# A change to a kernel

A Trainium2 kernel in raw Bass. Each change is traced through the code before it is run; then its result is given, and at the end why.

## The inputs

From the reference program:

~~~python
kernel_name = 'mk_seq_preln_d2_jaxref_r4_2d83eb'
~~~

The reference program's inputs, by name, type and shape:

~~~text
L0_attn_x: float32 [2, 1024, 512]
L0_attn_Wq: float32 [16, 512, 32]
L0_attn_bq: float32 [16, 32]
L0_attn_Wk: float32 [16, 512, 32]
L0_attn_bk: float32 [16, 32]
L0_attn_Wv: float32 [16, 512, 32]
L0_attn_bv: float32 [16, 32]
L0_attn_Wo: float32 [512, 512]
L0_attn_bo: float32 [512]
L0_ffn_gate_w: float32 [32, 512]
L0_ffn_w_gate_proj: float32 [32, 192, 512]
L0_ffn_w_up_proj: float32 [32, 192, 512]
L0_ffn_w_down_proj: float32 [32, 512, 192]
L1_attn_w_in: float32 [2048, 512]
L1_attn_w_param: float32 [2064, 512]
L1_attn_w_out: float32 [512, 1024]
L1_ffn_lut: float32 [16]
L1_ffn_gate_idx: int32 [1376, 512]
L1_ffn_up_idx: int32 [1376, 512]
L1_ffn_down_idx: int32 [512, 1376]
~~~

## The kernel

This version passes the check below. Parts that the changes do not touch are left out, as marked.

~~~python
import math
import concourse.bass as bass
from concourse import mybir
from collections import namedtuple
from contextlib import ExitStack
F32 = mybir.dt.float32
I32 = mybir.dt.int32
ALU = mybir.AluOpType
ACT = mybir.ActivationFunctionType
AX = mybir.AxisListType
P = 128
N_TOK = 2048
D = 512
KD = D // P
TILES = N_TOK // P
GROUP = 512
GROUPS = N_TOK // GROUP
# ... lines 18 to 26 left out
BATCH = 2
T = N_TOK // BATCH
# ... lines 29 to 31 left out
def semaphores(ctx, nc):
    taken = []
# ... lines 34 to 38 left out
    def sem(name):
        taken.append(nc.alloc_semaphore(name))
        return taken[-1]
# ... lines 42 to 46 left out
def load_tokens(nc, x_in, x_res, ident):
    x_loaded = [nc.alloc_semaphore(f"x_loaded{q}") for q in range(QUARTERS)]
    with ExitStack() as ctx:
        ident_zeroed = ctx.enter_context(nc.semaphore("ident_zeroed"))
        block = ctx.enter_context(nc.Block())
        @block.sync
        def _(sp):
            load_quarter(sp, x_in, x_res, 0, x_loaded[0])
        @block.gpsimd
        def _(pool):
            pool.memset(ident[:, :], 0.0).then_inc(ident_zeroed, 1)
            pool.wait_ge(ident_zeroed, 1)
            pool.affine_select(out=ident[:, :], in_=ident[:, :], compare_op=ALU.not_equal, fill=1.0,
                               base=0, pattern=[[-1, P]], channel_multiplier=1)
# ... lines 61 to 64 left out
SUM_W = N_TOK // (P // HEADS)
# ... lines 66 to 81 left out
def attention(nc, block, sem, x_in, x_res, x_loaded, ident, w, b_qk, b_v, wo, bo, w_raw, w_split):
    qk = {n: nc.dram_tensor(f"{n}_parts", (HEADS, 2, DH, 2 * BATCH + 1, GROUP), F32).ap()[:, :, :, :2 * BATCH, :].rearrange("h a d (s b) t -> h a d s b t", s=2) for n in "qk"}
    with ExitStack() as ctx:
        v_rows = ctx.enter_context(nc.sbuf_tensor("v_rows", [P, TILES, D], F32))
        yT = nc.dram_tensor("yT", (HEADS, DH, N_TOK), F32).ap()
        all_sums = nc.dram_tensor("prob_sums", (HEADS, N_TOK), F32).ap()
        HALF, HB = T // 2, TB // 2
        sems = norm_and_project(nc, block, sem, x_in, x_res, x_loaded, ident, w, b_qk, b_v, bo, qk, v_rows)
        sb = lambda n, s, dt=F32: ctx.enter_context(nc.sbuf_tensor(n, s, dt))
# ... lines 91 to 109 left out
        attended = Attended(yT, all_sums, wo_hi, wo_lo, wo_split, in_chunk, in_head, of_head, y, y_hi, y_lo, of_chunk, raw_wo[:, 0, :SUM_W], raw_wo[:, 0, SUM_W:],
# ... lines 111 to 117 left out
def norm_and_project(nc, block, sem, x_in, x_res, x_loaded, ident, w, b_qk, b_v, bo, qk, v_rows):
    MT = 2 * D // P
    HT = P // DH
    PS = 4
    BUFS = 3
    XB = 2
    SUB = GROUP // P
# ... lines 125 to 133 left out
    with ExitStack() as ctx:
        sb = lambda n, s, dt=F32: ctx.enter_context(nc.sbuf_tensor(n, s, dt))
        x_hi, x_lo = sb("a_x_hi", [P, GROUPS, KD, GROUP], F32R), sb("a_x_lo", [P, GROUPS, KD, GROUP], F32R)
        w_hi, w_lo = sb("w_qkv_hi", [P, KD, 3 * D], F32R), sb("w_qkv_lo", [P, KD, 3 * D], F32R)
        stats, mv, xn = sb("a_ln_stats", [P, TILES, 6]), sb("a_ln_mv", [P, TILES, 2]), sb("a_ln_xn", [P, XB, D])
# ... lines 139 to 143 left out
        ps = [ctx.enter_context(nc.psum_tensor(f"qk_ps{i}", [P, GROUP], F32)) for i in range(PS)]
        ps_v = [ctx.enter_context(nc.psum_tensor(f"v_ps{i}", [P, D], F32)) for i in range(2)]
        stats_done, aggregated, var_done, std_done, rstd_done, xn_ready, transposed, x_hi_done, x_lo_done, w_hi_done, w_lo_done = [
# ... lines 147 to 149 left out
        bias_o_loaded, bias_loaded, product, hi_done, lo_done, v_product, v_added = (
# ... lines 151 to 163 left out
        def _(sp):
            def load_w(c):
                for n in range(c * KD, (c + 1) * KD):
                    col, k = PIECES[n]
                    if n >= STAGES:
                        sp.wait_ge(w_lo_done, n - STAGES + 1)
                    sp.dma_start(stage[n % STAGES][:, :], w[k * P:(k + 1) * P, col * D:(col + 1) * D]).then_inc(w_loaded[n % STAGES], 16)
            def load_x(q):
                load_quarter(sp, x_in, x_res, q, x_loaded[q])
            load_w(0)
            load_x(1)
            sp.dma_start(bias[:, :], b_qk).then_inc(bias_loaded, 16)
            sp.dma_start(bias_v[:, :], b_v.partition_broadcast(P)).then_inc(bias_loaded, 16)
            load_x(2)
            load_w(1)
            load_x(3)
            load_w(2)
            sp.dma_start(bias_o[:, :], bo.partition_broadcast(P)).then_inc(bias_o_loaded, 16)
            for n in range(FIRST_HEADS):
                store_hi(sp, n)
        @block.gpsimd
        def _(pool):
            def split_w(n):
                pool.wait_ge(w_hi_done, n + 1)
                nc.gpsimd.tensor_tensor(part_of(w_lo, n), stage[n % STAGES][:, :], part_of(w_hi, n).bitcast(F32), ALU.subtract).then_inc(w_lo_done, 1)
            for n in range(2 * KD):
                split_w(n)
            for n in range(len(STEPS)):
                pool.wait_ge(lo_done, n + 1)
                pool.dma_start(home(n, 1), lo[:, n % BUFS, :].bitcast(F32)).then_inc(lo_stored[n % BUFS], 16)
                if n < KD:
                    split_w(2 * KD + n)
        @block.tensor
        def _(pe):
# ... lines 198 to 204 left out
            def project(n):
# ... lines 206 to 214 left out
                terms = [(k, a, x) for k in range(KD) for a, x in ((w_hi, x_hi), (w_lo, x_hi), (w_hi, x_lo))]
# ... lines 216 to 218 left out
            def values(t):
# ... lines 220 to 223 left out
                terms = [(k, x, a) for k in range(KD) for x, a in ((x_hi, w_hi), (x_lo, w_hi), (x_hi, w_lo))]
# ... lines 225 to 345 left out
def attend(nc, block, sem, projected, own, qk, v_rows, yT, all_sums, w_raw, w_split, raw, parts_of, wo, wo_hi, wo_lo, wo_split, q_st, k_st,
           v_pair, probs, y_st, raw_wo, neg_max, both_max, max_cols, ident, ident_r, ident_bf, mask, mask_T, marks, warm):
    E = 2
    BODIES = HEADS // E
    HALF = T // 2
# ... lines 351 to 361 left out
    BUFS = 3
# ... lines 363 to 368 left out
    with ExitStack() as ctx:
        (raw_gu, raw_dn), (gu_parts, dn_parts) = raw, parts_of
        pb = lambda n, w: ctx.enter_context(nc.psum_tensor(n, [P, w], F32))
# ... lines 372 to 375 left out
        masked, ones_made, consts, k_marked, rows_done, max_done, joined, parts_done, turned, shift_ready, cols_done, exp_done, v_ready, pv_done, turns_begun, warmed = [
# ... lines 377 to 385 left out
        after = lambda it, e: (it, e + 1) if e + 1 < E else (it + 1, 0)
        before = lambda it, e: (it, e - 1) if e > 0 else (it - 1, E - 1)
        @block.gpsimd
        def _(pool):
# ... lines 390 to 428 left out
            def split_down(it, e, x, final):
                u = unit(it, e)
                p = u * 2 + x
                hi, lo, rest = dn_parts[:, :D], dn_parts[:, D:2 * D], dn_parts[:, 2 * D:]
# ... lines 433 to 481 left out
        def _(sp):
# ... lines 483 to 493 left out
            def store_y(u, half):
                sp.wait_ge(y_done, u * 2 + half + 2)
                cols = slice(half * HALF, (half + 1) * HALF)
                for a in range(BATCH):
                    toks = slice(a * T + half * HALF, a * T + (half + 1) * HALF)
# ... lines 499 to 564 left out
        def _(pe):
            pe.sem_inc(pv_done, BATCH * RING)
            pe.sem_inc(max_done, BUFS)
            def rows(it, e, n):
                a, tb, c, w = ROWS[n]
                ps = ps_r[n % BUFS]
# ... lines 571 to 596 left out
            def columns(it, e, j, a):
                u = unit(it, e)
                s, t0, width = CHUNKS[j]
                ps = ps_c[(j * BATCH + a) % BUFS]
# ... lines 601 to 709 left out
        def _(dve):
# ... lines 711 to 726 left out
            def parts(it, e, half):
# ... lines 728 to 739 left out
                with nc.allow_low_precision(reason="one difference, rounded once to the type that the products read"):
                    nc.vector.tensor_reduce(of_batch[:, :, :, 1], pairs, AX.X, ALU.add).then_inc(parts_done, 1)
            def evacuate(it, e, half):
                u = unit(it, e)
                toks = slice(half * HALF, (half + 1) * HALF)
                dve.wait_ge(pv_done, u * PER_UNIT + (PER_UNIT if half else 8) + BATCH * RING)
                dve.wait_ge(y_stored[half], (u + 1) * 64)
                nc.vector.tensor_copy(y_st[:, toks], ps_y[:, :]).then_inc(y_done, 1)
# ... lines 748 to 774 left out
            def mark_rows():
# ... lines 776 to 778 left out
                nc.vector.tensor_reduce(own.in_chunk[:, :], rows.rearrange("p h a -> p a h"), AX.X, ALU.add).then_inc(own.marked, 1)
                nc.vector.tensor_reduce(own.in_head[:, :], rows, AX.X, ALU.add).then_inc(own.marked, 1)
                dve.wait_ge(own.marked, 2)
                nc.vector.tensor_copy(own.of_head[:, :].rearrange("p (h d) -> p h d", d=DH), own.in_head[:, :].unsqueeze(2).to_broadcast([P, HEADS, DH])).then_inc(own.marked, 1)
# ... lines 783 to 786 left out
            def low_early(k):
                dve.wait_ge(own.hi_done, k + 1)
                nc.vector.tensor_tensor(own.y_lo[k], ps_r[k][:, :], own.y_hi[k].bitcast(F32), ALU.subtract).then_inc(own.lo_done, 1)
            maxima(0, 0, 0, N_LOW)
            parts(0, 0, 0)
            maxima(0, 0, N_LOW, PER_UNIT)
            parts(0, 0, 1)
# ... lines 794 to 801 stand in the diff
    HT = P // DH
    Y_BUFS, BUFS, OUTS = len(attended.y), EARLY, 5
    LAST = GROUPS - 1
    of_tile = lambda i: ORDER[i // SUB] * SUB + i % SUB
    early_rows, late_rows = slice(0, EARLY_ROWS), slice(EARLY_ROWS, P)
    yT, all_sums, wo_hi, wo_lo, of_head, y, y_hi, y_lo, of_chunk = [
        t for t in (attended.yT, attended.all_sums, attended.wo_hi, attended.wo_lo, attended.of_head, attended.y, attended.y_hi, attended.y_lo, attended.of_chunk)]
    loaded, sums_loaded, inverted, spread, chunk_taken, y_ready, hi_done, lo_done = [
        t for t in (attended.loaded, attended.sums_loaded, attended.inverted, attended.spread, attended.chunk_taken, attended.y_ready, attended.hi_done, attended.lo_done)]
    with ExitStack() as ctx:
        sb = lambda n, s: ctx.enter_context(nc.sbuf_tensor("m_ln_" + n, s, F32))
        stats, mv, stage = sb("stats", [P, TILES, 6]), sb("mv", [P, TILES, 2]), sb("stage", [P, KD, EXPERTS])
        var_eps, std, rstd, shift = [sb(n, [P, TILES]) for n in ("var_eps", "std", "rstd", "shift")]
# ... lines 815 to 820 stand in the diff
                                       "hi_done", "lo_done", "rows_stored")]
        gw_loaded, gw_hi_done, gw_lo_done = sem("gw_loaded"), sem("gw_hi_done"), sem("gw_lo_done")
        of_group = lambda g: slice(g * SUB, (g + 1) * SUB)
        toks = lambda i: slice(i * P, (i + 1) * P)
        @block.sync
        def _(sp):
            sp.dma_start(attended.sums_b[late_rows, :], all_sums[EARLY_HEADS:, :].rearrange("h (a t) -> (h a) t", t=SUM_W)).then_inc(sums_loaded[2], 16)
            for n, (q, k) in list(enumerate(STEPS))[Y_BUFS:]:
                g = ORDER[q]
                sp.wait_ge(y_ready, n - Y_BUFS + 1)
                heads = yT[k * HT:(k + 1) * HT, :, g * GROUP:(g + 1) * GROUP].rearrange("h d t -> (h d) t")
                sp.dma_start(y[n % Y_BUFS], heads).then_inc(loaded[n % Y_BUFS], 16)
                if n == Y_BUFS:
# ... lines 834 to 840 stand in the diff
                g, k = STEPS[n]
                if n >= BUFS:
                    pe.wait_ge(lo_done, n - BUFS + 1)
                rows = early_rows if k < EARLY else late_rows
# ... lines 845 to 851 left out
            def project_tile(n, s):
                g, k = STEPS[n]
                i = g * SUB + s
                if k == 0 and i >= OUTS:
                    pe.wait_ge(added, i - OUTS + 1)
                for m, (yt, w) in enumerate([(y_hi, wo_hi), (y_lo, wo_hi), (y_hi, wo_lo)]):
                    last = nc.tensor.matmul(ps_o[i % OUTS][:, :], yt[n % BUFS][:, s * P:(s + 1) * P], w[:, k, :], start=(k == 0 and m == 0), stop=(k == KD - 1 and m == 2))
                if k == KD - 1:
                    last.then_inc(product, 1)
                elif s == SUB - 1:
                    last.then_inc(step_done, 1)
            def turn(i):
                pe.wait_ge(xn_ready, i + 1)
                if i >= BUFS:
                    pe.wait_ge(x_lo_done, i - BUFS + 1)
# ... lines 867 to 872 stand in the diff
                if n == SUB:
                    pe.wait_ge(attended.y_done, 2 * HEADS + 1)
                for s in range(SUB):
                    project_tile(n, s)
                if n == EARLY - 1:
                    for later in range(EARLY, 2 * EARLY):
                        spread_inverse(later)
                if n >= EARLY and n + BUFS < len(STEPS):
# ... lines 881 to 886 stand in the diff
                if q >= 2:
                    act.wait_ge(spread, (q - 1) * KD)
                inverse = attended.inverse_b if q >= 2 and rows == late_rows else attended.inverse
                mark_chunks(nc, inverse, rows, ORDER[q], attended.in_chunk, of_chunk[q % 2], chunk_taken)
            def deviations(g):
                act.wait_ge(var_done, g + 1)
                nc.scalar.activation(std[:, of_group(g)], var_eps[:, of_group(g)], ACT.Sqrt).then_inc(std_done, 1)
# ... lines 894 to 899 stand in the diff
            take_chunks(1, late_rows)
            for n, (group, at) in list(enumerate(STEPS))[EARLY:]:
                act.wait_ge(y_ready, n + 1)
                if n >= BUFS:
                    g, k = STEPS[n - BUFS]
                    if k == KD - 1:
                        act.wait_ge(product, (g + 1) * SUB)
                    else:
                        act.wait_ge(step_done, g * (KD - 1) + k + 1)
                nc.scalar.copy(y_hi[n % BUFS], ps_n[n % BUFS][:, :]).then_inc(hi_done, 1)
                if at == 0 and 0 < group < LAST:
# ... lines 911 to 913 left out
                if n == Y_BUFS:
                    act.wait_ge(gw_loaded, 16)
                    nc.scalar.copy(gw_hi[:, :, :], stage[:, :, :]).then_inc(gw_hi_done, 1)
                if at == 0 and group >= 2:
                    deviations(group - 2)
                if at >= 2 and group >= 2:
                    for i in range(2):
                        normalize((group - 2) * SUB + (at - 2) * 2 + i)
            deviations(LAST - 1)
            for i in range(TILES):
                act.wait_ge(transposed, i + 1)
                nc.scalar.copy(x_hi[:, :, toks(of_tile(i))], ps_x[i % BUFS]).then_inc(x_hi_done, 1)
                if i < SUB:
                    normalize((LAST - 1) * SUB + i)
                if i == SUB:
# ... lines 929 to 934 stand in the diff
                dve.wait_ge(loaded[n % Y_BUFS], 16 * (n // Y_BUFS + 1 + (n % Y_BUFS == EARLY)))
                dve.wait_ge(spread, n + 1)
                nc.vector.tensor_tensor(ps_n[n % BUFS][:, :], y[n % Y_BUFS], ps_n[n % BUFS][:, :], ALU.mult).then_inc(y_ready, 1)
            def low_part(n):
                dve.wait_ge(hi_done, n + 1)
                nc.vector.tensor_tensor(y_lo[n % BUFS], ps_n[n % BUFS][:, :], y_hi[n % BUFS].bitcast(F32), ALU.subtract).then_inc(lo_done, 1)
            def add(g):
                for s in range(SUB):
                    i = g * SUB + s
                    dve.wait_ge(product, i + 1)
                    nc.vector.tensor_tensor(x_res[:, of_tile(i), :], ps_o[i % OUTS][:, :], x_res[:, of_tile(i), :], ALU.add).then_inc(added, 1)
            def tile_stats(i):
                dve.wait_ge(added, i + 1)
                nc.vector.bn_stats(stats[:, i, :], x_res[:, of_tile(i), :]).then_inc(stats_done, 1)
# ... lines 949 to 952 left out
                dve.wait_ge(aggregated, (g + 1) * SUB)
                nc.vector.tensor_scalar_add(var_eps[:, of_group(g)], mv[:, of_group(g), 1], LN_EPS).then_inc(var_done, 1)
            def scales(g):
                dve.wait_ge(std_done, g + 1)
# ... lines 957 to 962 stand in the diff
            dve.wait_ge(sums_loaded[1], 16 * (BATCH * CHUNKS_A_GROUP + 1))
            divide_sums(nc, dve, attended.sums, attended.inverse, late_rows, inverted, 3)
            for n, (g, k) in list(enumerate(STEPS))[EARLY:]:
                if n == SUB:
                    dve.wait_ge(sums_loaded[2], 16)
                    divide_sums(nc, dve, attended.sums_b, attended.inverse_b, late_rows, inverted, 6)
# ... lines 969 to 980 left out
                if n == Y_BUFS + 1:
                    dve.wait_ge(gw_hi_done, 1)
                    nc.vector.tensor_tensor(gw_lo[:, :, :], stage[:, :, :], gw_hi[:, :, :].bitcast(F32), ALU.subtract).then_inc(gw_lo_done, 1)
            low_part(len(STEPS) - 1)
            moments(LAST - 1)
            add(LAST)
            scales(LAST - 1)
            for i in range(TILES):
                low_x(i)
                if i < SUB:
                    tile_stats(LAST * SUB + i)
                if i == SUB - 1:
# ... lines 993 to 999 stand in the diff
REST_E = INTER_E - P
W_GU = KD * 2 * INTER_E
REST_W = D
# ... lines 1003 to 1012 left out
ROW_W = D + EXPERTS
# ... lines 1014 to 1017 left out
PADDED = N_TOK + P
# ... lines 1019 to 1031 left out
def load_expert(nc, sp, j, block_meta, w_split, ring, gate_up_loaded, down_loaded, free=None):
# ... lines 1033 to 1045 left out
        sp.dma_start(dst.bitcast(F32), src, cond=new, bounds_check="skip_entire_dma").then_inc(loaded, 16)
def mixture_of_experts(nc, attention_block, block, sem, attended, x_res, ident, gate_wT, w_split, lut, idx, w_ffn, shared_block):
    x_rows = nc.dram_tensor("x_rows", (PADDED, ROW_W), F32).ap()
    acc = [nc.dram_tensor(f"expert_sum{b}", (PADDED, D), F32).ap() for b in range(2)]
    meta = nc.dram_tensor("block_meta", (3, BLOCK_COLS * P), I32).ap()
    acc_ready, pads_ready = [nc.alloc_semaphore(n) for n in ("acc_ready", "x_pads_ready")]
    with ExitStack() as ctx:
        sb = lambda n, s, dt=F32: ctx.enter_context(nc.sbuf_tensor(n, s, dt))
        block_meta, token_of = sb("block_meta_sb", [1, 3 * BLOCK_COLS * P], I32), sb("token_of", [P, BLOCKS], I32)
        xg = sb("m_xg", [P, X_TURNS * ROW_W])
        shared = Columns(xg)
        weight, chosen, zeros = shared.take([TILES, EXPERTS]), shared.take([TILES, EXPERTS]), shared.take([PADDED])
        gu_loaded, dn_loaded = [[nc.alloc_semaphore(f"m_{n}_loaded{b}") for b in range(U)] for n in ("gate_up", "down")]
# ... lines 1059 to 1135 stand in the diff
    PAIRS = TOP_K // PAIR
    assert N_TOK <= 2048 and max(BLOCKS, SLOTS) <= 2048
    with ExitStack() as ctx:
        sb = lambda n, s, dt=F32: ctx.enter_context(nc.sbuf_tensor("d_" + n, s, dt))
        chosen_bf, before, ones = sb("chosen_bf", [P, TILES, E], BF16), sb("before", [P, P], BF16), sb("ones", [P, P], BF16)
# ... lines 1141 to 1143 left out
        slot, slot_taken, top, slot_i = shared.take([TILES, E]), shared.take([TILES, E]), sb("top", [P, TILES, TOP_K]), sb("slot_i", [P, TILES, TOP_K], I32)
        block_of_i, place_of_i = sb("block_of_i", [P, TILES, TOP_K], I32), sb("place_of_i", [P, TILES, TOP_K], I32)
# ... lines 1146 to 1157 left out
        sem = lambda n: new_sem("d_" + n)
        weights_stored, constants, chosen_ready, converted, ranked, counted, placed = [
            sem(n) for n in ("weights_stored", "constants", "chosen_ready", "converted", "ranked", "counted", "placed")]
# ... lines 1161 to 1164 left out
        block = ctx.enter_context(nc.Block())
# ... lines 1166 to 1171 left out
        def _(pool):
            pool.memset(ones[:, :], 1.0).then_inc(constants, 1)
            pool.memset(before[:, :], 1.0).then_inc(constants, 1)
            pool.wait_ge(constants, 2)
            pool.affine_select(out=before[:, :], in_=before[:, :], compare_op=ALU.is_gt, fill=0.0,
                               base=0, pattern=[[1, P]], channel_multiplier=-1).then_inc(constants, 1)
            pool.iota(fill_i[:, :], pattern=[[SLOTS, PER_EXPERT]], base=0, channel_multiplier=0).then_inc(constants, 1)
            pool.iota(places_i[:, :], pattern=[[1, BLOCKS]], base=0, channel_multiplier=0).then_inc(constants, 1)
            pool.iota(token_i[:, :], pattern=[[P, TILES]], base=1, channel_multiplier=1).then_inc(constants, 1)
            pool.iota(block_i[:, :], pattern=[[1, C]], base=0, channel_multiplier=C).then_inc(constants, 1)
            pool.iota(turn_i[:, :], pattern=[[RING, RT]], base=RING, channel_multiplier=0).then_inc(constants, 1)
            pool.iota(pad_i[:, :], pattern=[[1, 1]], base=N_TOK + 1, channel_multiplier=1).then_inc(constants, 1)
        @block.scalar
        def _(act):
            act.wait_ge(constants, 5)
            nc.scalar.copy(places[:, :, :], places_i[:, :].unsqueeze(2).to_broadcast([P, BLOCKS, PAIR])).then_inc(places_spread, 1)
            act.wait_ge(converted, 6)
            for i in range(TILES):
                if i == 2:
                    act.wait_ge(weighted, 4)
                    act.dma_start(x_rows[:N_TOK, D:].rearrange("(n p) e -> p n e", p=P), routing[:, :, :]).then_inc(weights_stored, 16)
                act.wait_ge(mark_done, i + 1)
                if i >= B:
                    act.wait_ge(tokens_summed, i - B + 1)
                nc.scalar.activation(at_place[i % B][:, :, :], marked[i % 2][:, :, :], ACT.Copy, scale=token[:, i:i + 1]).then_inc(at_place_done, 1)
        @block.sync
        def _(sp):
            sp.wait_ge(plan_ready, 1)
            for q in range(3):
                sp.dma_start(meta[q:q + 1, :].rearrange("q (p c) -> p (q c)", p=P), meta_i[:, q, :]).then_inc(meta_stored, 16)
            sp.wait_ge(meta_stored, 48)
            sp.dma_start(block_meta[:, :], meta.rearrange("q j -> (q j)").partition_broadcast(1)).then_inc(meta_loaded, 16)
            sp.wait_ge(meta_loaded, 16)
            for j in range(RING):
                load_expert(nc, sp, j, block_meta, w_split, ring, gu_loaded[j], dn_loaded[j])
            sp.wait_ge(weights_stored, 16)
            sp.wait_ge(pads_ready, 16)
        @block.tensor
        def _(pe):
            pe.wait_ge(chosen_ready, 1)
            pe.wait_ge(constants, 3)
            for i in range(TILES):
                last = nc.tensor.matmul(ps_count[:, :], ones[:, :], chosen_bf[:, i, :], start=(i == 0), stop=(i == TILES - 1))
            last.then_inc(counted, 1)
            nc.tensor.matmul(ps_rank[:, :, :], before[:, :], chosen_bf[:, :, :], start=True, stop=False)
            for i in range(TILES - 1):
                after = TILES - 1 - i
                last = nc.tensor.matmul(ps_rank[:, i + 1:, :], ones[:, :], chosen_bf[:, i:i + 1, :].to_broadcast([P, after, E]), start=False, stop=(i == TILES - 2))
            last.then_inc(ranked, 1)
            for i in range(TILES):
                pe.wait_ge(at_place_done, i + 1)
                pe.wait_ge(in_block_done, i + 1)
                for k in range(TOP_K):
                    last = nc.tensor.matmul(ps_token[:, :], choice(at_place[i % B], k), choice(in_block[i % B], k),
                                            start=(i == 0 and k == 0), stop=(i == TILES - 1 and k == TOP_K - 1))
                last.then_inc(tokens_summed, 1)
# ... lines 1228 to 1307 left out
def experts(nc, x_res, ident, x_rows, acc, block_meta, token_of, w_split, acc_ready, lut, idx, w_ffn, xg_all, ring, gu_loaded, dn_loaded, shared_block):
# ... lines 1309 to 1312 left out
    GU_HI, GU_LO, DN_AT = 0, KD * GU_ROW, GU_ROWS * GU_ROW
    DN_HI, DN_LO, DN_REST = [DN_AT + n * DN_ROW for n in range(DN_ROWS)]
# ... lines 1315 to 1317 left out
    with ExitStack() as ctx:
        sb = lambda n, s, dt=F32: ctx.enter_context(nc.sbuf_tensor("m_" + n, s, dt))
        xg = [xg_all[:, b * ROW_W:(b + 1) * ROW_W] for b in range(X_TURNS)]
        x_hi, x_lo = [sb(f"xT_hi{b}", [P, KD, P], F32R) for b in range(2)], [sb(f"xT_lo{b}", [P, KD, P], F32R) for b in range(2)]
# ... lines 1322 to 1328 left out
        pb = lambda n, s: [ctx.enter_context(nc.psum_tensor(f"m_ps_{n}{b}", s, F32)) for b in range(2)]
        ps_x, ps_u, ps_h, ps_y = pb("x", [P, KD, P]), pb("u", [P, 512]), pb("h", [P, 2, 2 * P]), pb("y", [P, D])
        sem = lambda n: nc.alloc_semaphore("m_" + n)
        x_loaded, scattered = [sem(f"x_loaded{b}") for b in range(X_TURNS)], [sem(f"scattered{b}") for b in range(TURNS)]
        x_turned, x_hi_done, x_lo_done, up_done, silu_done, h_done, h_turned, h_hi_done, h_lo_done, down_done, y_done = [
# ... lines 1334 to 1337 left out
        block = shared_block.enter_context(nc.Block())
# ... lines 1339 to 1342 left out
        def _(sp):
            def load(it, b):
                j = it * U + b
                load_expert(nc, sp, j, block_meta, w_split, ring, gu_loaded[b], dn_loaded[b], (down_done, j + 1))
            for b in range(RING, U):
                load(0, b)
            with sp.Fori(1, BODIES) as it:
                for b in range(U):
                    load(it, b)
        @block.gpsimd
        def _(pool):
            LAG = 12
            rows_at = lambda j: bass.IndirectOffsetOnAxis(token_of[:, j:j + 1].bitcast(mybir.dt.uint32), 0)
            def gather(j):
                if j >= X_TURNS:
                    pool.wait_ge(h_done, j - X_TURNS + 1)
                pool.indirect_dma_start(xg[j % X_TURNS][:, :], None, x_rows, rows_at(j),
                                        bounds_check=PADDED - 1, oob_is_err=True).then_inc(x_loaded[j % X_TURNS], 16)
            def scatter(j):
                pool.wait_ge(y_done, j + 1)
                if j >= 2:
                    pool.wait_ge(scattered[(j - 2) % TURNS], (j - 2) // TURNS * 16 + 16)
                pool.indirect_dma_start(acc[j % 2], rows_at(j), y[j % TURNS], None,
                                        bounds_check=PADDED - 1, oob_is_err=True, compute_op=ALU.add).then_inc(scattered[j % TURNS], 16)
            pool.wait_ge(acc_ready, 16 * (2 + D // P))
            for j in range(BLOCKS + LAG):
                if j < BLOCKS:
                    gather(j)
                if j >= LAG:
                    scatter(j - LAG)
        @block.tensor
        def _(pe):
# ... lines 1375 to 1384 left out
            def up(it, j, b, w, place):
# ... lines 1386 to 1389 left out
                terms = [(x_hi, GU_HI), (x_lo, GU_HI), (x_hi, GU_LO)]
# ... lines 1391 to 1401 left out
            def down(m, b, w, turn, place):
# ... lines 1403 to 1406 left out
                terms = [(h_hi, 0, DN_HI), (h_lo, 0, DN_HI), (h_hi, 0, DN_LO), (h_hi, 1, DN_REST), (h_lo, 1, DN_REST)]
# ... lines 1408 to 1488 left out
        def _(dve):
# ... lines 1490 to 1515 left out
            def look_up(it, b):
# ... lines 1517 to 1527 left out
                def choose(level, k):
                    nc.vector.copy_predicated(value(k), bit(level), value(k + (1 << level - 1))).then_inc(lookup_step, 1)
# ... lines 1530 to 1576 left out
SEQS = 4
S_TOK = SEQS * SEQ_TOK
S_GROUPS = N_TOK // S_TOK
GATE_TILE = S_HEADS + S_HEADS // 2
HALVES = 2
HALF_TOK = S_TOK // HALVES
# ... lines 1583 to 1588 left out
        sb = lambda n, s: ctx.enter_context(nc.sbuf_tensor(n, s, F32))
# ... lines 1590 to 1601 left out
def load_bx(sp, proj, bx, g, half, part, loaded):
    toks = slice(half * HALF_TOK, (half + 1) * HALF_TOK)
    heads = proj[0:S_HEADS, part * STATE:(part + 1) * STATE, bass.ds(g * S_TOK + half * HALF_TOK, HALF_TOK)].rearrange("h p t -> p h t")
    sp.dma_start(bx[rows_of(part ^ half), :, toks], heads).then_inc(loaded, 16)
def load_c(sp, proj, c_st, g, half, loaded):
    toks = bass.ds(g * S_TOK + half * HALF_TOK, HALF_TOK)
# ... lines 1608 to 1611 left out
def project(nc, x_res, expert_sums, second, w_dt, w_proj, proj, ident, z_dram, cs_dram, csT, decay, a_chunk, mask, lut, idx, w_ffn, first_loads, sums_ready, shared_block):
    H = CHUNKS // P
    SUB = GROUP // P
    XB = 4
# ... lines 1616 to 1621 left out
    with ExitStack() as ctx:
        sb = lambda n, s, dt=F32: ctx.enter_context(nc.sbuf_tensor(n, s, dt))
        x_hi, x_lo = sb("s_x_hi", [P, KD, N_TOK], F32R), sb("s_x_lo", [P, KD, N_TOK], F32R)
        stats, mv, xn = sb("s_ln_stats", [P, TILES, 6]), sb("s_ln_mv", [P, TILES, 2]), sb("s_ln_xn", [P, XB, D])
# ... lines 1626 to 1636 left out
        ps = [ctx.enter_context(nc.psum_tensor(f"s_ps{g}", [P, GROUP], F32)) for g in range(GROUPS)]
        shared = [ctx.enter_context(nc.psum_tensor(f"s_shared{b}", [P, 2 * 512], F32)) for b in range(2)]
# ... lines 1639 to 1641 left out
        sem = semaphores(ctx, nc)
        parts_loaded = [sem(f"s_parts_loaded{p}") for p in range(PAIRS_OF_TILES)]
        parts_added, stats_done, aggregated, var_done, std_done, rstd_done, xn_ready, transposed, x_hi_done, x_lo_done = [
# ... lines 1645 to 1649 left out
        hi_done, lo_done, product, out_done = sem("s_hi_done"), sem("s_lo_done"), sem("s_product"), sem("s_out_done")
# ... lines 1651 to 1653 left out
        z_loaded, step, act_step, turned, cs_stored, numbered = [
            sem(n) for n in ("z_loaded", "decay_step", "decay_act_step", "decay_turned", "cs_stored", "positions_numbered")]
        block, scattered, scattered_all, y_done, early_lookups_stored = sums_ready
        ctx.callback(shared_block.close)
        pair = lambda p: slice(p * PAIR, (p + 1) * PAIR)
        toks = lambda i: slice(i * P, (i + 1) * P)
# ... lines 1660 to 1741 left out
        def _(pool):
            pool.wait_ge(y_done, BLOCKS)
            pool.wait_ge(early_lookups_stored, 16 * EARLY_LOOKUPS)
            pool.iota(order_int[:, :], pattern=[[1, S_HEADS], [S_HEADS, CHUNK_TOK]], base=0, channel_multiplier=0).then_inc(numbered, 1)
            pool.wait_ge(dt_hi_done, 1)
            nc.gpsimd.tensor_tensor(dt_lo[:, :, :], dt_raw[:, :, :], dt_hi[:, :, :].bitcast(F32), ALU.subtract).then_inc(dt_lo_done, 1)
            with pool.Fori(0, M_TILES // 2) as it:
                for b in range(2):
                    m = it * 2 + b
                    pool.wait_ge(loaded[b], it * 16 + 16)
                    pool.sem_inc(splits_begun, 1)
                    pool.wait_ge(product, m * GROUPS + GROUPS)
                    pool.sem_inc(splits_begun, 1)
                    nc.gpsimd.tensor_copy(w_hi[b][:, :, :], raw[b][:, :, :]).then_inc(hi_done, 1)
                    pool.wait_ge(hi_done, m + 1)
                    nc.gpsimd.tensor_tensor(w_lo[b][:, :, :], raw[b][:, :, :], w_hi[b][:, :, :].bitcast(F32), ALU.subtract).then_inc(lo_done, 1)
        @block.tensor
        def _(pe):
# ... lines 1760 to 1768 left out
            def project_z(g):
# ... lines 1770 to 1774 left out
                terms = [(x_hi, dt_hi), (x_lo, dt_hi), (x_hi, dt_lo)]
# ... lines 1776 to 1778 left out
            def tile_group(m, b, g):
                pe.wait_ge(out_done, m * GROUPS + g + 1)
                terms = [(w_hi[b], x_hi), (w_lo[b], x_hi), (w_hi[b], x_lo)]
# ... lines 1782 to 1786 left out
            for g in range(GROUPS):
                rest = list(range((g + 1) * SUB, min((g + 2) * SUB, TILES)))
# ... lines 1789 to 1965 left out
def scan(nc, x_res, ident, proj, cs_dram, csT, decay, a_chunk, mask, w_out, bx0, cs0, c0, bx_loaded, c_loaded, gate_loaded, cs_loaded):
# ... lines 1967 to 1970 left out
    PER_HALF = SEQS // HALVES
    LINKS = STEPS - 1
    BODIES = S_GROUPS // 2
    with ExitStack() as ctx:
        sb = lambda n, s: ctx.enter_context(nc.sbuf_tensor(n, s, F32))
# ... lines 1976 to 1988 left out
        pb = lambda n, w=512: ctx.enter_context(nc.psum_tensor(n, [P, w], F32))
        ps_sc, ps_y = pb("s_ps_sc", HALVES * 512), pb("s_ps_y", PER_HALF * 512)
        ps_bx, ps_st, ps_o = pb("s_ps_bx"), pb("s_ps_st"), [pb(f"s_ps_o{b}") for b in range(2)]
        sem = nc.alloc_semaphore
# ... lines 1993 to 1998 left out
        block = ctx.enter_context(nc.Block())
# ... lines 2000 to 2267 left out
    SUB = GROUP // P
# ... lines 2269 to 2277 left out
        sb = lambda n, s, dt=F32: ctx.enter_context(nc.sbuf_tensor(n, s, dt))
        x_hi, x_lo = sb("f_x_hi", [P, KD, N_TOK], F32R), sb("f_x_lo", [P, KD, N_TOK], F32R)
# ... lines 2280 to 2285 left out
        stats, mv, xn = sb("f_ln_stats", [P, TILES, 6]), sb("f_ln_mv", [P, TILES, 2]), sb("f_ln_xn", [P, SUB, D])
        var_eps, std, rstd = sb("f_ln_var_eps", [P, TILES]), sb("f_ln_std", [P, TILES]), sb("f_ln_rstd", [P, TILES])
        ps_g, ps_u = [[ctx.enter_context(nc.psum_tensor(f"f_ps_{c}{b}", [P, GROUP], F32)) for b in range(2)] for c in "gu"]
        ps_o = [ctx.enter_context(nc.psum_tensor(f"f_ps_o{s}", [P, D], F32)) for s in range(SUB)]
        sem = nc.alloc_semaphore
        loaded = [sem(f"f_loaded{b}") for b in range(2)]
        stored = sem("out_stored")
        w_hi_done, w_lo_done, up_done, silu_done, h_done, hi_done, lo_done, down_done, added = [
            sem("f_" + n) for n in ("w_hi_done", "w_lo_done", "up_done", "silu_done", "h_done", "hi_done", "lo_done", "down_done", "added")]
        stats_done, aggregated, var_done, std_done, rstd_done, xn_ready, transposed, x_hi_done, x_lo_done, first_loaded, first_hi_done, first_lo_done = [
            sem("f_ln_" + n) for n in ("stats_done", "aggregated", "var_done", "std_done", "rstd_done", "xn_ready", "transposed", "hi_done", "lo_done",
                                       "first_loaded", "first_hi_done", "first_lo_done")]
        block = ctx.enter_context(nc.Block())
        AHEAD = 3
        tiles_of = lambda g: range(g * SUB, (g + 1) * SUB)
        turned = [t[:, :].rearrange("p (k t) -> p k t", k=KD) for t in ps_o]
# ... lines 2302 to 2306 left out
        def _(sp):
            def load(j, b, rows):
                sp.wait_ge(w_lo_done, j + 1)
                for part, w in ((0, gate), (1, up)):
                    dst = raw[b][:, part, :].rearrange("p (k i) -> p k i", i=P)[:, :, :rows]
                    sp.dma_start(dst, w[:, :, bass.ds(j * P, rows)]).then_inc(loaded[b], 16)
                sp.dma_start(raw[b][:rows, 2, :], down[bass.ds(j * P, rows), :]).then_inc(loaded[b], 16)
            for part, w in ((0, gate), (1, up)):
                sp.dma_start(by_k(first[:, part, :]), w[:, :, :P]).then_inc(first_loaded, 16)
            sp.dma_start(first[:, 2, :], down[:P, :]).then_inc(first_loaded, 16)
            load(1, 1, P)
            with sp.Fori(1, BODIES) as it:
                for b in range(2):
                    load(it * 2 + b, b, P)
            load(2 * BODIES, 0, LAST_ROWS)
            out_rows = out.rearrange("(n p) d -> p n d", p=P)
            for i in range(TILES):
                sp.wait_ge(added, SUB + BODIES * RUNS * SUB + i + 1)
                sp.dma_start(out_rows[:, i, :], x_res[:, i, :]).then_inc(stored, 16)
            sp.wait_ge(stored, 16 * TILES)
        @block.gpsimd
        def _(pool):
            for part in range(PARTS):
                pool.wait_ge(first_hi_done, part + 1)
                nc.gpsimd.tensor_tensor(w_lo[0][:, part, :], first[:, part, :], w_hi[0][:, part, :].bitcast(F32), ALU.subtract).then_inc(first_lo_done, 1)
# ... lines 2332 to 2542 left out
def build_program(nc, t, out):
    with ExitStack() as ctx:
        x_res = ctx.enter_context(nc.sbuf_tensor("x_res", [P, TILES, D], F32))
        ident = ctx.enter_context(nc.sbuf_tensor("ident", [P, P], F32))
# ... lines 2547 to 2550 left out
        sem = semaphores(attention_block, nc)
        block = attention_block.enter_context(nc.Block())
        attended = attention(nc, block, sem, t["x"], x_res, x_loaded, ident, t["w_qkv"], t["b_qk"], t["b_v"], t["wo"], t["bo"], t["w_experts"], w_split)
        shared = ExitStack()
        expert_sums, sums_ready = mixture_of_experts(nc, attention_block, block, sem, attended, x_res, ident, t["gate_wT"], w_split, t["lut"], t["idx"], w_ffn, shared)
# ... lines 2556 to 2601 left out
~~~

## The check

Each version is built for the chip and then run in the instruction-level simulator with its race detector on. The run must end, and the outputs must be finite and agree with the reference within bounds. A version can fail by a data race, a semaphore race, a deadlock, NaN or inf, wrong values, a read of memory that it has not written, or a refusal by the build. The simulator fills memory that was never written with NaN and refuses most reads of bytes that still belong to an earlier tile.

## Change 1, to the kernel above

~~~diff
--- before.py
+++ after.py
@@ -794,8 +794,7 @@
             for it in range(BODIES):
                 body(it, it == 0, it == BODIES - 1)
             evacuate(BODIES - 1, E - 1, 1)
-Normalized = namedtuple("Normalized", "transposed x_lo_done gw_lo_done rows_stored")
-def project_and_normalize(nc, block, sem, attended, x_res, ident, x_hi, x_lo, xn, gate_wT, gw_hi, gw_lo, rows_out):
+def project_and_route(nc, block, sem, attended, x_res, ident, x_hi, x_lo, xn, gate_wT, gw, x_rows, weight, chosen, zeros, acc, acc_ready, pads_ready):
     SUB = GROUP // P
     STEPS = [(g, k) for g in range(GROUPS) for k in range(KD)]
     ORDER = [0, 2, 1, 3]
@@ -815,6 +814,13 @@
         ps_n = [ctx.enter_context(nc.psum_tensor(f"o_ps_n{b}", [P, GROUP], F32)) for b in range(BUFS)]
         ps_o = [ctx.enter_context(nc.psum_tensor(f"o_ps_o{b}", [P, D], F32)) for b in range(OUTS)]
         ps_x = [t[:, :].rearrange("p (k t) -> p k t", k=KD) for t in ps_n]
+        TAKEN, TERMS = -3.0e38, 2
+        gw_hi, gw_lo = gw[:, :, :EXPERTS], gw[:, :, EXPERTS:]
+        logits, shifted, rest = [sb(n, [P, TILES, EXPERTS]) for n in ("logits", "shifted", "rest")]
+        top, logits_T, join = sb("top", [P, TILES, TOP_K]), sb("logits_T", [P, N_TOK])[:TERMS * EXPERTS, :], sb("join_terms", [P, EXPERTS])
+        ps_T, ps_logits = ps_o[:GROUPS], ps_o[GROUPS][:, :].rearrange("p (n e) -> p n e", n=TILES)
+        routed, copied, turned, taken, top_found, shift_found, rest_found, zeroed, joined = [
+            sem("r_" + n) for n in ("routed", "copied", "turned", "taken", "top_found", "shift_found", "rest_found", "zeroed", "terms_joined")]
         step_done, product, added = [sem("o_" + n) for n in ("step_done", "product", "added")]
         stats_done, aggregated, var_done, std_done, rstd_done, shift_ready, xn_ready, transposed, x_hi_done, x_lo_done, rows_stored = [
             sem("m_ln_" + n) for n in ("stats_done", "aggregated", "var_done", "std_done", "rstd_done", "shift_ready", "xn_ready", "transposed",
@@ -834,7 +840,18 @@
                     sp.dma_start(stage[:, :, :], gate_wT.rearrange("(k p) e -> p k e", p=P)).then_inc(gw_loaded, 16)
             for i in range(TILES):
                 sp.wait_ge(xn_ready, i + 1)
-                sp.dma_start(rows_out[toks(of_tile(i)), :], xn[:, i, :]).then_inc(rows_stored, 16)
+                sp.dma_start(x_rows[toks(of_tile(i)), :D], xn[:, i, :]).then_inc(rows_stored, 16)
+            sp.wait_ge(zeroed, 1)
+            sp.dma_start(x_rows[N_TOK:, :], zeros[:, :ROW_W]).then_inc(pads_ready, 16)
+            sp.dma_start(acc[0][:N_TOK, :].rearrange("(n p) d -> p n d", p=P), x_res[:, :, :]).then_inc(acc_ready, 16)
+            sp.dma_start(acc[0][N_TOK:, :], zeros[:, :D]).then_inc(acc_ready, 16)
+            for a in range(D // P):
+                sp.dma_start(acc[1].rearrange("(p n) d -> p (n d)", p=P)[:, a * PADDED:(a + 1) * PADDED], zeros[:, :]).then_inc(acc_ready, 16)
+        @block.gpsimd
+        def _(pool):
+            pool.wait_ge(transposed, TILES)
+            pool.wait_ge(rows_stored, 16 * TILES)
+            pool.memset(zeros[:, :], 0.0).then_inc(zeroed, 1)
         @block.tensor
         def _(pe):
             def spread_inverse(n):
@@ -867,6 +884,25 @@
                 for k in range(KD):
                     last = nc.tensor.transpose(ps_x[i % BUFS][:, k, :], xn[:, i, k * P:(k + 1) * P], ident[:, :])
                 last.then_inc(transposed, 1)
+            def scores(q):
+                group = slice(ORDER[q] * GROUP, (ORDER[q] + 1) * GROUP)
+                pe.wait_ge(x_lo_done, (q + 1) * SUB)
+                if q == 0:
+                    pe.wait_ge(gw_lo_done, 1)
+                    pe.wait_ge(added, TILES)
+                nc.tensor.matmul(ps_T[q][:TERMS * EXPERTS, :], gw[:, 0, :], x_hi[:, 0, group], start=True, stop=False)
+                for k in range(KD):
+                    nc.tensor.matmul(ps_T[q][:EXPERTS, :], gw_hi[:, k, :], x_lo[:, k, group], start=False, stop=False)
+                for k in range(1, KD):
+                    last = nc.tensor.matmul(ps_T[q][:TERMS * EXPERTS, :], gw[:, k, :], x_hi[:, k, group], start=False, stop=(k == KD - 1))
+                last.then_inc(routed, 1)
+            def turn_scores(q):
+                pe.wait_ge(copied, q + 1)
+                if q == 0:
+                    pe.wait_ge(joined, 1)
+                for i in range(q * SUB, (q + 1) * SUB):
+                    last = nc.tensor.matmul(ps_logits[:, of_tile(i), :], logits_T[:, toks(of_tile(i))], join[:TERMS * EXPERTS, :], start=True, stop=True)
+                last.then_inc(turned, 1)
             pe.wait_ge(attended.wo_split, 4)
             for n in range(len(STEPS)):
                 pe.wait_ge(lo_done, n + 1)
@@ -881,6 +917,13 @@
                     spread_inverse(n + BUFS)
             for i in range(TILES):
                 turn(i)
+                if i > SUB and i % SUB == 2:
+                    scores(i // SUB - 1)
+                    if i > 2 * SUB:
+                        turn_scores(i // SUB - 2)
+            scores(LAST)
+            for q in (LAST - 1, LAST):
+                turn_scores(q)
         @block.scalar
         def _(act):
             def take_chunks(q, rows):
@@ -894,6 +937,13 @@
             def normalize(i):
                 act.wait_ge(shift_ready, i // SUB + 1)
                 nc.scalar.activation(xn[:, i, :], x_res[:, of_tile(i), :], ACT.Identity, bias=shift[:, i:i + 1], scale=rstd[:, i:i + 1]).then_inc(xn_ready, 1)
+            def take_scores(q):
+                act.wait_ge(routed, q + 1)
+                nc.scalar.copy(logits_T[:, ORDER[q] * GROUP:(ORDER[q] + 1) * GROUP], ps_T[q][:TERMS * EXPERTS, :]).then_inc(copied, 1)
+            def take_logits(q):
+                tiles = slice(ORDER[q] * SUB, (ORDER[q] + 1) * SUB)
+                act.wait_ge(turned, q + 1)
+                nc.scalar.copy(logits[:, tiles, :], ps_logits[:, tiles, :]).then_inc(taken, 1)
             act.wait_ge(inverted, 6)
             take_chunks(0, late_rows)
             take_chunks(1, early_rows)
@@ -929,6 +979,18 @@
                     deviations(LAST)
                 if SUB < i <= 2 * SUB:
                     normalize(LAST * SUB + i - SUB - 1)
+                if i in (2 * SUB, 3 * SUB):
+                    take_scores(i // SUB - 2)
+                if i == 3 * SUB + 2:
+                    take_logits(0)
+            take_scores(LAST - 1)
+            take_logits(1)
+            take_scores(LAST)
+            take_logits(LAST - 1)
+            take_logits(LAST)
+            act.wait_ge(shift_found, GROUPS)
+            act.wait_ge(rows_stored, 16 * TILES)
+            nc.scalar.activation(weight[:, :, :], shifted[:, :, :], ACT.Exp)
         @block.vector
         def _(dve):
             def divide(n):
@@ -957,6 +1019,15 @@
                 nc.vector.reciprocal(rstd[:, of_group(g)], std[:, of_group(g)]).then_inc(rstd_done, 1)
                 dve.wait_ge(rstd_done, g + 1)
                 nc.vector.scalar_tensor_tensor(shift[:, of_group(g)], mv[:, of_group(g), 0], -1.0, rstd[:, of_group(g)], ALU.mult, ALU.mult).then_inc(shift_ready, 1)
+            def choose(q):
+                tiles = slice(ORDER[q] * SUB, (ORDER[q] + 1) * SUB)
+                dve.wait_ge(taken, q + 1)
+                for i in range(tiles.start, tiles.stop):
+                    nc.vector.max(top[:, i, :], logits[:, i, :]).then_inc(top_found, 1)
+                dve.wait_ge(top_found, (q + 1) * SUB)
+                nc.vector.tensor_tensor(shifted[:, tiles, :], logits[:, tiles, :], top[:, tiles, 0:1].to_broadcast([P, SUB, EXPERTS]), ALU.subtract).then_inc(shift_found, 1)
+                for i in range(tiles.start, tiles.stop):
+                    nc.vector.match_replace(rest[:, i, :], top[:, i, :], logits[:, i, :], TAKEN).then_inc(rest_found, 1)
             def low_x(i):
                 dve.wait_ge(x_hi_done, i + 1)
                 nc.vector.tensor_tensor(x_lo[:, :, toks(of_tile(i))], ps_x[i % BUFS], x_hi[:, :, toks(of_tile(i))].bitcast(F32), ALU.subtract).then_inc(x_lo_done, 1)
@@ -993,7 +1064,13 @@
                     moments(LAST)
                 if i == SUB + 1:
                     scales(LAST)
-        return Normalized(transposed, x_lo_done, gw_lo_done, rows_stored)
+                if i == SUB + 2:
+                    nc.vector.tensor_reduce(join[:, :], ident[:, :].rearrange("p (b e) -> p e b", e=EXPERTS), AX.X, ALU.add).then_inc(joined, 1)
+            for q in range(GROUPS):
+                choose(q)
+            dve.wait_ge(rest_found, TILES)
+            dve.wait_ge(rows_stored, 16 * TILES)
+            nc.vector.tensor_single_scalar(chosen[:, :, :], rest[:, :, :], TAKEN, ALU.is_equal)
 EXPERTS = 32
 TOP_K = 8
 INTER_E = 192
@@ -1059,77 +1136,14 @@
         with ExitStack() as first:
             sb_f = lambda n, s: first.enter_context(nc.sbuf_tensor(n, s, F32R))
             x_hi, x_lo = sb_f("m_x_hi", [P, KD, N_TOK]), sb_f("m_x_lo", [P, KD, N_TOK])
-            gw_hi, gw_lo = sb_f("gw_hi", [P, KD, EXPERTS]), sb_f("gw_lo", [P, KD, EXPERTS])
+            gw = sb_f("gate_w_parts", [P, KD, 2 * EXPERTS])
             xn = xg[:, :TILES * D].rearrange("p (n d) -> p n d", n=TILES)
-            normalized = project_and_normalize(nc, block, sem, attended, x_res, ident, x_hi, x_lo, xn, gate_wT, gw_hi, gw_lo, x_rows[:, :D])
-            route(nc, block, sem, normalized, x_res, x_hi, x_lo, gw_hi, gw_lo, weight, chosen, ident, zeros, acc, x_rows, acc_ready, pads_ready)
+            project_and_route(nc, block, sem, attended, x_res, ident, x_hi, x_lo, xn, gate_wT, gw, x_rows, weight, chosen, zeros, acc, acc_ready, pads_ready)
             attention_block.close()
         ring = sb("m_ring", [P, RING * SLOT], F32R)
         dispatch(nc, weight, chosen, x_rows, meta, block_meta, token_of, pads_ready, shared, ring, w_split, gu_loaded, dn_loaded)
         sums_ready = experts(nc, x_res, ident, x_rows, acc, block_meta, token_of, w_split, acc_ready, lut, idx, w_ffn, xg, ring, gu_loaded, dn_loaded, shared_block)
     return acc, sums_ready
-def route(nc, block, sem, normalized, x_res, x_hi, x_lo, gw_hi, gw_lo, weight, chosen, ident, zeros, acc, x_rows, acc_ready, pads_ready):
-    TAKEN = -3.0e38
-    with ExitStack() as ctx:
-        sb = lambda n, s: ctx.enter_context(nc.sbuf_tensor(n, s, F32))
-        logits, shifted = sb("logits", [P, TILES, EXPERTS]), sb("shifted", [P, TILES, EXPERTS])
-        rest = sb("rest", [P, TILES, EXPERTS])
-        top = sb("top", [P, TILES, TOP_K])
-        logits_T = ctx.enter_context(nc.sbuf_tensor("logits_T", [EXPERTS, N_TOK], F32))
-        ps_T = [ctx.enter_context(nc.psum_tensor(f"ps_logits_T{g}", [P, GROUP], F32)) for g in range(GROUPS)]
-        ps = ctx.enter_context(nc.psum_tensor("ps_logits", [P, TILES, EXPERTS], F32))
-        product, copied, turned, step = sem("logits_done"), sem("logits_copied"), sem("logits_turned"), sem("route_step")
-        constants = sem("route_constants")
-        rows_stored_all = 16 * TILES
-        @block.gpsimd
-        def _(pool):
-            pool.wait_ge(normalized.transposed, TILES)
-            pool.wait_ge(normalized.rows_stored, rows_stored_all)
-            pool.memset(zeros[:, :], 0.0).then_inc(constants, 1)
-        @block.sync
-        def _(sp):
-            sp.wait_ge(constants, 1)
-            sp.dma_start(x_rows[N_TOK:, :], zeros[:, :ROW_W]).then_inc(pads_ready, 16)
-            sp.dma_start(acc[0][:N_TOK, :].rearrange("(n p) d -> p n d", p=P), x_res[:, :, :]).then_inc(acc_ready, 16)
-            sp.dma_start(acc[0][N_TOK:, :], zeros[:, :D]).then_inc(acc_ready, 16)
-            for a in range(D // P):
-                sp.dma_start(acc[1].rearrange("(p n) d -> p (n d)", p=P)[:, a * PADDED:(a + 1) * PADDED], zeros[:, :]).then_inc(acc_ready, 16)
-        @block.tensor
-        def _(pe):
-            pe.wait_ge(normalized.gw_lo_done, 1)
-            pe.wait_ge(normalized.x_lo_done, TILES)
-            for g in range(GROUPS):
-                terms = [(x_hi, gw_hi), (x_lo, gw_hi), (x_hi, gw_lo)]
-                for n, (k, (x, w)) in enumerate([(k, t) for k in range(KD) for t in terms]):
-                    last = nc.tensor.matmul(ps_T[g][:EXPERTS, :], w[:, k, :], x[:, k, g * GROUP:(g + 1) * GROUP], start=(n == 0), stop=(n == 3 * KD - 1))
-                last.then_inc(product, 1)
-            for i in range(TILES):
-                if i % (TILES // GROUPS) == 0:
-                    pe.wait_ge(copied, i // (TILES // GROUPS) + 1)
-                last = nc.tensor.transpose(ps[:, i, :], logits_T[:, i * P:(i + 1) * P], ident[:EXPERTS, :EXPERTS])
-            last.then_inc(turned, 1)
-        @block.scalar
-        def _(act):
-            for g in range(GROUPS):
-                act.wait_ge(product, g + 1)
-                nc.scalar.copy(logits_T[:, g * GROUP:(g + 1) * GROUP], ps_T[g][:EXPERTS, :]).then_inc(copied, 1)
-            act.wait_ge(turned, 1)
-            nc.scalar.copy(logits[:, :, :], ps[:, :, :]).then_inc(copied, 1)
-            act.wait_ge(step, TILES + 1)
-            act.wait_ge(normalized.rows_stored, rows_stored_all)
-            nc.scalar.activation(weight[:, :, :], shifted[:, :, :], ACT.Exp)
-        @block.vector
-        def _(dve):
-            dve.wait_ge(copied, GROUPS + 1)
-            for i in range(TILES):
-                nc.vector.max(top[:, i, :], logits[:, i, :]).then_inc(step, 1)
-            dve.wait_ge(step, TILES)
-            nc.vector.tensor_tensor(shifted[:, :, :], logits[:, :, :], top[:, :, 0:1].to_broadcast([P, TILES, EXPERTS]), ALU.subtract).then_inc(step, 1)
-            for i in range(TILES):
-                nc.vector.match_replace(rest[:, i, :], top[:, i, :], logits[:, i, :], TAKEN).then_inc(step, 1)
-            dve.wait_ge(step, 2 * TILES + 1)
-            dve.wait_ge(normalized.rows_stored, rows_stored_all)
-            nc.vector.tensor_single_scalar(chosen[:, :, :], rest[:, :, :], TAKEN, ALU.is_equal)
 def dispatch(nc, weight, chosen, x_rows, meta, block_meta, token_of, pads_ready, shared, ring, w_split, gu_loaded, dn_loaded):
     E, C, RT, B = EXPERTS, BLOCK_COLS, 8, 4
     PAIR = 2
~~~

### Trace

1. Hunks in order.
- `project_and_normalize` becomes `project_and_route`.
- New SBUF: `logits`, `shifted`, `rest`, `top`, `logits_T`, `join`. New PSUM views: `ps_T = ps_o[:4]`, and `ps_logits` on `ps_o[4]`. Nine new semaphores.
- SP now issues the stores of pads and `acc`; Pool zeroes `zeros`.
- PE gains `scores` and `turn_scores`, woven into the turn loop.
- ACT gains `take_scores`, `take_logits` and the final Exp.
- DVE gains `choose`, the `join` reduction and `chosen`.
- `gw_hi` and `gw_lo` become halves of one `gw`. The old `route` goes.

2. Space. `logits`, `shifted` and `rest` are 2 KiB each, `top` 512 B and `logits_T` 8 KiB, all held by `route` before. New are `join` (128 B) and the overlap with the `m_ln_` buffers (stats 384, mv 128, stage 512, four small ones 256). Growth is about 1.4 KiB. The total cannot be formed from the printed lines.

3. Arithmetic of `scores`. Does the packed weight give three terms? `gw[:, k, :]` has 64 columns, so rows 0-31 of `ps_T[q]` hold hi·x_hi and rows 32-63 hold lo·x_hi. The `x_lo` products go to `[:EXPERTS]`. The first matmul has `start=True` over all 64 rows (quadrants 0 and 1), and the later ones add. Over k, `x_hi` is taken at 0 and at 1 to 3, `x_lo` at 0 to 3. All terms are present.

4. `join`. `"p (b e) -> p e b"` sums `ident` over four blocks, giving 1 where p % 32 == e. With K = 64, rows 0-31 and 32-63 fold into 32 logits, and the output is [128 tokens, 32]. `joined` comes from DVE at i = 6, and PE waits for it at q = 0. The values hold.

5. Reuse of `ps_o`. Could `scores(0)` overwrite a projection tile that DVE still reads? `pe.wait_ge(added, TILES)` requires all sixteen additions, and `add(LAST)` precedes the `low_x` loop. This covers bank 4 as well. Closed.

6. Writers of the operands. `scores(q)` waits `x_lo_done >= (q+1)*SUB`, and tile i is written at `of_tile(i)`, so group ORDER[q] is complete, `x_hi` included. `gw_lo_done >= 1` follows `gw_hi_done`. Every slice of `logits_T`, `ps_logits` and `logits` uses ORDER consistently.

7. Deadlock. PE calls: i = 6 scores(0); i = 10 scores(1), turn_scores(0); i = 14 scores(2), turn_scores(1); then scores(3), turn_scores(2), turn_scores(3). ACT calls: i = 8 take_scores(0), after the last `normalize`; i = 12 take_scores(1); i = 14 take_logits(0). At ACT i = 8 `routed >= 1` needs turn(6) and four `x_lo`, which are behind it. At PE i = 10 `copied >= 1` needs ACT i = 8, which needs nine transposes. At PE i = 14 `copied >= 2` needs ACT i = 12, with thirteen transposes and `routed >= 2`. No cycle appears.

8. Aliasing of `weight`, `chosen` and `zeros` with `xn`. `weight` waits `rows_stored` 256, and ACT has passed `transposed >= 16`. DVE reaches `chosen` after `low_x(15)`, hence after the transposes, and also waits `rows_stored`. Pool has both waits. Closed.

9. `choose`. `taken >= q+1`, `top_found >= (q+1)*4`, `shift_found` total 4, `rest_found` total 16. Each producer is ordered in one queue, so the counts name one set of increments.

10. Bank 4, `ps_logits`. The old code copied once, after `turned >= 1` for all sixteen transposes; now copies alternate with writes into the same 2 KiB bank. What holds `turn_scores(q+1)` back until `take_logits(q)` has read? PE waits only `pe.wait_ge(copied, q + 1)`. `take_logits` increments `taken`, and only DVE waits on that.

11. First case: turn_scores(1) needs `copied >= 2`, from ACT i = 12, while take_logits(0) is at ACT i = 14. PE's other waits there are `x_lo_done` counts of tiles before 14 and `xn_ready >= 15`, from ACT i = 7, so nothing orders the pair.

12. Last case: ACT runs take_scores(3), which makes `copied` 4, then take_logits(2), whose `turned >= 3` can already stand. turn_scores(3) waits for exactly `copied >= 4`. PE therefore writes columns 32·of_tile of bank 4 on all 128 partitions while ACT reads the other 128 columns of that bank. The bytes are disjoint (groups ORDER[3] and ORDER[2]), but bank and quadrants are the same. The Trainium skill's PSUM page says that TensorE writes and ScalarE reads on one bank and quadrant collide even at disjoint columns, and that guarding goes by bank. Both are released by about the same event, so overlap in time is likely.

13. Could `start=True` damage the logits of other tiles? It clears bits, not data, and each output is one matmul, so the values would stand.

14. Ranking. Values, waits and aliases close. The open fault is the unordered PE write against the ACT read in bank 4, met at i = 14 or at the tail. The remaining doubt is whether the detector counts disjoint bytes of one bank. The forecast is a bank conflict reported as a data race.

Verdict before the run: it fails with a data race (chance of passing: 36 in 100).

### Result

The version failed with a data race.

~~~text
PsumBankConflict: PSUM bank conflict (core 0): Activation READ(o_ps_o4) and the earlier PE WRITE(o_ps_o4) both use PSUM bank 7, partitions 0-31, and nothing orders them: the earlier instruction is PE instruction #2492 and engine Activation is only synchronized with PE instructions through #2480.
Prior Instruction I-8281 :  PE Matmult out=[dt.float32@o_ps_o4_set+352:[[512, 128], [1, 32]]] in=[dt.float32@m_ln_join_terms_set:[[32, 64], [1, 32]], dt.float32@m_ln_logits_T_set+1408:[[2048, 64], [1, 128]]] start_tensor_calc=True stop_tensor_calc=True tile_size=(64, 128) tile_position=(0, 0)  update:S[r_turned]++1
Current Instruction I-8460 : ACT TensorCopy wait:S[r_turned]>=1 out=[dt.float32@m_ln_logits_set:[[512, 128], [1, 128]]] in=[dt.float32@o_ps_o4_set:[[512, 128], [1, 128]]]  update:S[r_taken]++1
~~~

## Trying a fix

Steps 10 and 11 found it. Offset 352 is tile 11, the last matmul of `turn_scores(1)`; the `S[r_turned]>=1` copy is `take_logits(0)`. PE must wait for `taken >= q` before later writes, which also covers step 12's tail case and keeps the copies per group.

~~~diff
--- before.py
+++ after.py
@@ -901,4 +901,6 @@
                 if q == 0:
                     pe.wait_ge(joined, 1)
+                else:
+                    pe.wait_ge(taken, q)
                 for i in range(q * SUB, (q + 1) * SUB):
                     last = nc.tensor.matmul(ps_logits[:, of_tile(i), :], logits_T[:, toks(of_tile(i))], join[:TERMS * EXPERTS, :], start=True, stop=True)
~~~

Each write into bank 4 after group 0 now follows the previous ACT read. At i = 14, `take_logits(0)` needs only fifteen transposes and `turned >= 1`, both behind PE; in the tail, `take_logits(1)` and `take_logits(2)` likewise need only earlier PE work, so no cycle forms. No space or count changes. A fault hidden behind the first, or values in the packed product, is the remaining risk. Chance of passing: 88 in 100.

The patched version passed the check.

The run confirms that `pe.wait_ge(taken, q)` orders the bank and that no deadlock or wrong value follows; the patched version was not run on a chip. It cures the fault and keeps the split copies. Given up: PE cannot turn the next group into bank 4 while ACT copies the group before it, which is the very overlap that the rule forbids. `scores(q)` writes `ps_T` and does not take the new wait itself. Another place is ACT's order: each `take_logits(q)` before `take_scores(q + 1)`, so that the old `copied` wait covers the read.

## Why change 1 failed

The deciding rule stands in the message and in the Trainium skill's PSUM page: accesses of two engines must be ordered by bank and quadrant, not by address. In the old `route` no matmul into the bank followed its single copy, so the one wait sufficed.

By the PSUM page a chip would be harmed whenever the two overlap: a hardware error, and mostly wrong data for the read.

The trace in hindsight. The forecast was right, and steps 10 and 11 decided it. Step 12's tail pair was also unordered in the code, though not reported; the patched version orders it too. The steps did not list `turn_scores(2)` against `take_logits(1)`, open in the same way: `take_scores(2)` releases the former before the latter issues. The same wait closes it.

Step 12 has one slip: ACT reads "the other 128 columns of that bank". The bank holds 16·32 = 512 columns, so 384 lie outside the PE write and ACT reads 128 of them. The doubt in step 14, whether disjoint bytes of one bank count, is settled: they do. The printed code was enough for the deciding steps.

To carry over. When a single copy out of a PSUM bank is split into pieces that alternate with further matmuls into the same quadrants of that bank, check that each matmul is ordered after the earlier piece's read and each read after every earlier matmul there, even where columns are disjoint.
